# A change to a kernel

A Trainium2 kernel in raw Bass. Each change is traced through the code before it is run; then its result is given, and at the end why.

## The inputs

The reference program's inputs, by name, type and shape:

~~~text
x: float32 [64, 128, 128]
ctx_512: float32 [64, 120, 64]
L0_xattn_Wq: float32 [128, 128]
L0_xattn_Wkv: float32 [256, 64]
L0_xattn_Wo: float32 [128, 128]
L0_ffn_Wr: float32 [8, 128]
L0_ffn_br: float32 [8]
L0_ffn_W1: float32 [8, 512, 128]
L0_ffn_b1: float32 [8, 512]
L0_ffn_W2: float32 [8, 128, 512]
L0_ffn_b2: float32 [8, 128]
L1_xattn_ln1_g: float32 [128]
L1_xattn_ln1_b: float32 [128]
L1_xattn_ln2_g: float32 [128]
L1_xattn_ln2_b: float32 [128]
L1_xattn_a1_wq: float32 [16, 128, 32]
L1_xattn_a1_wk: float32 [16, 128, 32]
L1_xattn_a1_wv: float32 [16, 128, 32]
L1_xattn_a1_li1_w: float32 [512, 128]
L1_xattn_a1_li1_b: float32 [128]
L1_xattn_a1_lnx_g: float32 [128]
L1_xattn_a1_lnx_b: float32 [128]
L1_xattn_a1_lny_g: float32 [128]
L1_xattn_a1_lny_b: float32 [128]
L1_xattn_a1_ln3_g: float32 [128]
L1_xattn_a1_ln3_b: float32 [128]
L1_xattn_a1_li2_w: float32 [128, 512]
L1_xattn_a1_li2_b: float32 [512]
L1_xattn_a1_li3_w: float32 [512, 128]
L1_xattn_a1_li3_b: float32 [128]
L1_xattn_a2_wq: float32 [16, 128, 32]
L1_xattn_a2_wk: float32 [16, 64, 32]
L1_xattn_a2_wv: float32 [16, 64, 32]
L1_xattn_a2_li1_w: float32 [512, 128]
L1_xattn_a2_li1_b: float32 [128]
L1_xattn_a2_lnx_g: float32 [128]
L1_xattn_a2_lnx_b: float32 [128]
L1_xattn_a2_lny_g: float32 [64]
L1_xattn_a2_lny_b: float32 [64]
L1_xattn_a2_ln3_g: float32 [128]
L1_xattn_a2_ln3_b: float32 [128]
L1_xattn_a2_li2_w: float32 [128, 512]
L1_xattn_a2_li2_b: float32 [512]
L1_xattn_a2_li3_w: float32 [512, 128]
L1_xattn_a2_li3_b: float32 [128]
L1_ffn_router_w: float32 [128, 64]
L1_ffn_w1: float32 [64, 128, 128]
L1_ffn_w2: float32 [64, 64, 128]
~~~

## The kernel

This version passes the check below. Parts that the changes do not touch are left out, as marked.

~~~python
import concourse.bass as bass
from concourse import mybir
from contextlib import ExitStack
F32 = mybir.dt.float32
BF16 = mybir.dt.bfloat16
I32 = mybir.dt.int32
U32 = mybir.dt.uint32
ALU = mybir.AluOpType
ACT = mybir.ActivationFunctionType
AX = mybir.AxisListType
P = 128
TOK = 128
CTX = 120
LAT = 64
HEADS = 16
# ... lines 16 to 21 stand in the diff
EPS = 1e-5
def positive(n):
    return not isinstance(n, int) or n > 0
# ... lines 25 to 31 left out
def build_program(nc, t, out, NB=64):
    NTOK = NB * TOK
    TILES0 = NB + E0
# ... lines 35 to 39 left out
    xs_d = nc.dram_tensor("xs_d", (SLOTS0, P), F32).ap()
    y0_d = nc.dram_tensor("y0_d", (NTOK, P), F32).ap()
    list0_d = nc.dram_tensor("list0_d", (SLOTS0, 1), I32).ap()
# ... lines 43 to 46 left out
    with ctx:
        def sb(name, shape, dt=F32):
            return ctx.enter_context(nc.sbuf_tensor(name, shape, dt))
        def sem(name):
            return ctx.enter_context(nc.semaphore(name))
        xres = sb("xres", [P, NB, P])
        ctx_sb = sb("ctx_sb", [CTX, NB, LAT])
        pover = sb("pover", [P, NB, E1])
        big = sb("big", [P, 12288])
# ... lines 56 to 62 left out
        cst_i = sb("cst_i", [P, CSTI_WIDTH], I32)
        ident = cst[:, 0:128]
# ... lines 65 to 69 left out
        tilenum = cst[0:1, 238:238 + TILES0]
        dimcol = cst[:, 318:446].rearrange("p (g m) -> p g m", g=NG)
        kone = cst[:, 446:450]
# ... lines 73 to 85 stand in the diff
        wq, wk, wv, li1, li2, li3 = ([sb(f"{n}{a}", [P, 512]) for a in (1, 2)]
                                     for n in ("wq", "wk", "wv", "li1", "li2", "li3"))
        b2c = [sb(f"b2c{a}", [P, 4]) for a in (1, 2)]
        li1b, li3b, g_ln, b_ln = ([sb(f"{n}{a}", [P, P]) for a in (1, 2)]
                                  for n in ("li1b", "li3b", "g_ln", "b_ln"))
# ... lines 91 to 97 stand in the diff
        pTm = sb("pTm", [P, 2, 512])
        rd = sb("rd", [P, HEADS])
        rdx = sb("rdx", [P, 2 * P])
        rS = sb("rS", [P, 512])
        oT = sb("oT", [P, 2, 512])
# ... lines 103 to 108 left out
        denT = sb("denT", [P, 512])
# ... lines 110 to 112 left out
        shared = sb("shared", [P, 1024])
        xxb = shared[:, 0:512].rearrange("p (u d) -> p u d", d=P)
# ... lines 115 to 121 stand in the diff
        z3T = sb("z3T", [P, P])
        xnS = sb("xnS", [P, 2, P])
        xnT = sb("xnT", [P, P])
        st_h, st_x, st_c, st_3, st_n = (sb(n, [P, 10]) for n in
                                        ("st_h", "st_x", "st_c", "st_3", "st_n"))
        lg = sb("lg", [P, E1])
        v8 = sb("v8", [P, 8])
        i8 = sb("i8", [P, 8], U32)
# ... lines 130 to 138 left out
        mask_b = sb("mask_b", [P, E1], BF16)
        mask_f = sb("mask_f", [P, E1])
        count0 = sb("count0", [P, E0])
        count1 = sb("count1", [P, E1])
        pos = sb("pos", [P, E1])
        posw = sb("posw", [P, E1])
# ... lines 145 to 150 stand in the diff
        RING = 8
        RC = 8
        ids = denT[:, 0:TILES0].bitcast(I32)
# ... lines 154 to 167 left out
        etile_i = sb("etile_i", [1, TILES0], I32)
        base_i = sb("base_i", [1, TILES0], I32)
        filled_i = sb("filled_i", [1, E0], I32)
# ... lines 171 to 177 stand in the diff
        nm_part = [nm.rearrange("p (g k) -> p g k", g=NG)[:, :, 4 * k:4 * k + 4] for k in range(3)]
        nm_up = nm.bitcast(BF16).rearrange("p (k o) -> p k o", o=2)[:, :, 1]
        nm_upper = [nm_up.rearrange("p (g k) -> p g k", g=NG)[:, :, 4 * k:4 * k + 4] for k in range(2)]
# ... lines 181 to 193 left out
        bank += [ctx.enter_context(nc.psum_tensor(f"bank{i}", [P, 512], F32)) for i in range(4, 8)]
        obank, dbank = bank[4], bank[5]
        m0, m1 = bank[6], bank[7]
# ... lines 197 to 201 left out
        s_made = sem("s_made")
        s_init = sem("s_init")
        s_c0 = sem("s_c0")
# ... lines 205 to 211 stand in the diff
        s_scoreT, s_pexp, s_pmask = sem("s_scoreT"), sem("s_pexp"), sem("s_pmask")
        s_den, s_denT = sem("s_den"), sem("s_denT")
        s_val, s_oTb = sem("s_val"), sem("s_oTb")
        s_hvar, s_hrstd = sem("s_hvar"), sem("s_hrstd")
        s_xvar, s_xrstd = sem("s_xvar"), sem("s_xrstd")
        s_csix, s_cvar, s_crstd = sem("s_csix"), sem("s_cvar"), sem("s_crstd")
        s_hadd, s_nadd, s_cadd = sem("s_hadd"), sem("s_nadd"), sem("s_cadd")
# ... lines 219 to 227 left out
        s_li1 = sem("s_li1")
# ... lines 229 to 238 left out
        s_nvar, s_nrstd = sem("s_nvar"), sem("s_nrstd")
        s_xn, s_xnt, s_xnT = sem("s_xn"), sem("s_xnt"), sem("s_xnT")
        s_lgps = sem("s_lgps")
        s_lg = sem("s_lg")
# ... lines 243 to 245 left out
        s_cum = sem("s_cum")
        s_pos = sem("s_pos")
        s_cumr = sem("s_cumr")
        s_dest = sem("s_dest")
        s_sc = [sem("s_sc_even"), sem("s_sc_odd")]
        s_sc1 = [sem("s_sc1_even"), sem("s_sc1_odd")]
        s_map, s_filled, s_pad = sem("s_map"), sem("s_filled"), sem("s_pad")
        s_wS = sem("s_wS")
        s_ids = [sem(f"s_ids{k}") for k in range(RING)]
        s_g = [sem(f"s_g{k}") for k in range(RING)]
        s_gt, s_gT = sem("s_gt"), sem("s_gT")
        s_hps, s_h = sem("s_hps"), sem("s_h")
        s_htr, s_hT = sem("s_htr"), sem("s_hT")
        s_yps, s_y = sem("s_yps"), sem("s_y")
        s_ysc = [sem(f"s_ysc{k}") for k in range(RING)]
        s_w1 = sem("s_w1")
        s_xpay = sem("s_xpay")
        s_init1 = sem("s_init1")
        s_sil = sem("s_sil")
# ... lines 265 to 273 left out
        NINIT = -(-(SLOTS0 // P) // P)
        class Work:
# ... lines 276 to 282 left out
            def n(self, each, k=0):
                return self.i * (self.per * each) + ((self.base + self.off) * each + k)
# ... lines 285 to 290 left out
            def pair(self, each):
                return self.i * each + self.first // 2 * each
# ... lines 293 to 322 left out
        def slot_uses(i, k, d):
            return i + (k - d) // RING
        block = ctx.enter_context(nc.Block())
        @block.sync
        def _(sp):
# ... lines 328 to 381 left out
            def half_a(at):
# ... lines 383 to 389 left out
                if u:
                    sp.dma_start(c_rows[u.batch], zeros4).then_inc(s_c0, 16)
# ... lines 392 to 403 left out
            for e in range(E0):
                at = sp.value_load(filled_i[0:1, e:e + 1], min_val=0, max_val=E0 * REGION0)
                n = 9 if e == E0 - 1 else 1
                sp.dma_start(xs_d[bass.ds(at, n * P), :].rearrange("(p a) d -> p a d", a=n),
                             zeros[:, :].unsqueeze(1).to_broadcast([P, n, P])).then_inc(s_pad, 16)
            for s in range(2):
                sp.wait_ge(s_sc[s], 32 * (NB // 2))
            sp.wait_ge(s_map, 1)
            sp.wait_ge(s_pad, 16 * E0)
            def tile_ids(i, k, more):
                j = i * RING + k
                at = sp.value_load(base_i[0:1, bass.ds(j, 1)], min_val=0, max_val=SLOTS0 - P)
                if positive(n := i * 32):
                    sp.wait_ge(s_ids[k], n)
                    sp.nop(nofuse=True)
                sp.dma_start(ids[:, j:j + 1], list0_d[bass.ds(at, P), :]).then_inc(s_ids[k], 16)
                if positive(n := j + 1 - RING):
                    sp.wait_ge(s_gt, n)
                    sp.nop(nofuse=True)
                sp.dma_start(xg[:, k, :], xs_d[bass.ds(at, P), :]).then_inc(s_ids[k], 16)
            ring_rounds(sp, TILES0, tile_ids, lambda last: None)
            for k in range(RING):
                sp.wait_ge(s_ysc[k], 16 * (TILES0 // RING))
            sp.wait_ge(s_y, TILES0)
            def half_b(at):
                y, t3 = at(4), at(-3)
                if y and y.a == 0:
                    if positive(n := y.b(1, -1)):
                        sp.wait_ge(s_x2, n)
                        sp.nop(nofuse=True)
                    sp.dma_start(yb[:, y.bs, :], y0_d[bass.ds(y.batch * P, P), :])\
                        .then_inc(s_y0[y.bs], 16)
# ... lines 436 to 441 left out
            for s in range(2):
                sp.wait_ge(s_sc1[s], 64 * (NB // 2))
            def load_rows1(j):
                if positive(n := j // RING):
                    sp.wait_ge(s_ysc[j % RING], 16 * (TILES0 // RING + n))
                    sp.nop(nofuse=True)
                sp.dma_start(xg1[:, j % RING, :], xs1_v[:, j, :]).then_inc(s_g[j % RING], 16)
            for j in range(RING):
                load_rows1(j)
# ... lines 451 to 459 left out
                sp.wait_ge(s_yld[k], 16 * (E1 // RING))
            for q in range(2):
                sp.dma_start(y127[E1 * q:E1 * q + E1, :], y127_d).then_inc(s_y127d, 16)
            for k in range(RING):
                sp.wait_ge(s_ysc[k], 16 * ((TILES0 + E1) // RING))
            c_v4 = c_d.rearrange("(t k) d -> t k d", k=TOPK)
            def load_c(i, k):
                if positive(n := (i * RC + k) - RC + 1):
                    sp.wait_ge(s_cs, n)
                    sp.nop(nofuse=True)
                sp.dma_start(cb[k].rearrange("p (k d) -> p k d", k=TOPK),
                             c_v4[bass.ds((i * RC + k) * P, P), :, :]).then_inc(s_cld[k], 16)
# ... lines 472 to 488 left out
        def _(pe):
            mm, tr = nc.tensor.matmul, nc.tensor.transpose
            def router_logits(v, b, w, n):
                pe.wait_ge(s_xnT, v.gb(1, 1))
                mm(b[:, 0:n], xnT[:, :], w[:, :], start=True, stop=True).then_inc(s_lgps, 1)
            def router_counts(v, b, n):
                pe.wait_ge(s_mask, v.gb(1, 1))
                mm(b[:, 0:n], ltri[:, :], mask_b[:, 0:n], start=True, stop=True)
                mm(b[:, n:2 * n], onesb[:, :], mask_b[:, 0:n], start=True, stop=True)\
                    .then_inc(s_cum, 1)
            pe.wait_ge(s_const, 80)
            pe.wait_ge(s_load0, 16 * 6)
            pe.wait_ge(s_made, 4)
            pe.wait_ge(s_x[0], 32)
            def score_rows_a(u):
# ... lines 504 to 506 left out
                for k in range(2):
                    if positive(n := u.n(2, k - 1)):
                        pe.wait_ge(s_aexp, n)
# ... lines 510 to 516 left out
            def score_columns_a(u):
                s = u.slot
                pe.wait_ge(s_anmT, u.n(1, 1))
                for j in range(4):
                    q = j // 2
                    for g in range(NG):
                        r = slice(32 * g, 32 * g + 32)
                        last = mm(core[0:CTX, g, j * P:(j + 1) * P], kT2[r, s, j * CTX:(j + 1) * CTX],
                                  qT[r, s, q * P:(q + 1) * P], start=True, stop=True)
# ... lines 526 to 545 stand in the diff
                if t3:
                    pe.wait_ge(s_res, t3.n(1, 1))
                if h:
                    pe.wait_ge(s_z, h.n(1, 1))
                    tr(m0[:, 0:P], zS[:, :], ident)
                    tr(m0[0:LAT, P:P + CTX], ctx_sb[:, h.batch, :], ident[0:CTX, 0:CTX]).then_inc(s_ht, 1)
                if u:
# ... lines 553 to 573 stand in the diff
                        pe.wait_ge(s_oT, t2.n(1, 1))
                    tr(obank[:, 0:P], nma[:, 0:P], ident)
                    tr(obank[:, P:2 * P], nma[:, 16:P + 16], ident).then_inc(s_anmt, 1)
                if t2:
# ... lines 578 to 596 stand in the diff
            def tokens_in(u, q):
# ... lines 598 to 604 left out
                tr(bank[q][:, 0:P], xg1[:, k, 0:P] if u.base else xg[:, k, :], ident).then_inc(s_gt, 1)
# ... lines 606 to 646 left out
            def score_rows(u):
                s, T = u.slot, u.T
# ... lines 649 to 665 left out
            def values_b(t):
                s, T = t.slot, t.T
# ... lines 668 to 677 left out
            def score_columns(u):
                s, T = u.slot, u.T
# ... lines 680 to 691 left out
            def half_b(at):
                u, t, t2, t3, t4, t6, h = (at(0), at(-1), at(-2), at(-3), at(-4), at(-6), at(1))
# ... lines 694 to 828 left out
        def _(act):
            af = nc.scalar.activation
            act.wait_ge(s_x[0], 32)
            def half_a(at):
                u, t, t3, h = at(0), at(-1), at(-3), at(1)
                if h:
# ... lines 835 to 849 stand in the diff
                    last.then_inc(s_k, 1)
                if u:
                    act.wait_ge(s_acols, u.n(1, 1))
                    for k in range(2):
                        dst = pTmb[k][0:CTX, :, :] if u.slot else pTb[0:CTX, 2 * k:2 * k + 2, :]
                        af(dst, core[0:CTX, 2 * k:2 * k + 2, :], ACT.Exp).then_inc(s_aexp, 1)
# ... lines 856 to 863 stand in the diff
            pipeline_a(act, half_a)
# ... lines 865 to 898 left out
            def half_b(at):
                u, t2, t4, t5, h = at(0), at(-2), at(-4), at(-5), at(1)
# ... lines 901 to 958 left out
            def last_slot(u, k, q):
                act.wait_ge(s_y, u.count(1, 1))
                af(ylast[96:128, k, :], bank[6 + q][96:128, 0:P], ACT.Copy).then_inc(s_yl, 1)
# ... lines 962 to 977 left out
        def _(pool):
            g_ = nc.gpsimd
            def rstd(st, added, n, rows=P, a=1.0, c=EPS):
                g_.tensor_scalar(st[0:rows, 8:9], st[0:rows, 7:8], a, c, ALU.mult, ALU.add).then_inc(added, 1)
                pool.wait_ge(added, n)
                pool.nop(nofuse=True)
                return g_.tensor_tensor(st[0:rows, 9:10], st[0:rows, 8:9], neghalf[0:rows, :], ALU.pow)
            def normalise(dst, src, st, rows=P):
                return g_.tensor_scalar(dst, src, st[0:rows, 6:7], st[0:rows, 9:10],
                                        ALU.subtract, ALU.mult)
            pool.wait_ge(s_const, 80)
            def half_a(at):
                t2, t5, h2 = at(-2), at(-5), at(2)
                if h2:
# ... lines 992 to 1021 stand in the diff
                pool.nop(nofuse=True)
                g_.indirect_dma_start(out=dst, out_offset=bass.IndirectOffsetOnAxis(
                    ap=at.bitcast(U32), axis=0), in_=src[:, k, :], in_offset=None,
                    bounds_check=dst.shape[0] - 1, oob_is_err=False)\
                    .then_inc(s_ysc[k], 16)
            def context_roots(g):
# ... lines 1028 to 1030 left out
                g_.tensor_scalar(crs[:, b], cstat[:, b, 1], 1.0, EPS, ALU.mult, ALU.add).then_inc(s_cadd, 1)
# ... lines 1032 to 1055 left out
            def scatter_pick(v, k):
                if v and v.a:
# ... lines 1058 to 1060 left out
                    g_.indirect_dma_start(out=xs1_d, out_offset=bass.IndirectOffsetOnAxis(
                        ap=dest[:, v.bs, k:k + 1], axis=0), in_=xpay[:, v.bs, k, :],
                        in_offset=None, bounds_check=SLOTS1 - 1, oob_is_err=False)\
                        .then_inc(s_sc1[v.bs], 16)
            def half_b(at):
                u, t, t2, t3, t6, t7, t8, h2 = (at(0), at(-1), at(-2), at(-3), at(-6), at(-7),
# ... lines 1067 to 1112 left out
                if t:
                    pool.wait_ge(s_3var, t.l(1, 1))
                    pool.nop(nofuse=True)
                    rstd(st_3, s_3add, t.l(1, 1)).then_inc(s_3rstd, 1)
# ... lines 1117 to 1119 left out
            def step_c(i, k):
# ... lines 1121 to 1126 left out
                g_.tensor_tensor(csum2[:, k % 2, 0:256], cb[k][:, 0:256], cb[k][:, 256:512],
                                 ALU.add).then_inc(s_cs, 1)
# ... lines 1129 to 1131 left out
        def _(dve):
            v_ = nc.vector
            def after():
                dve.drain()
            def copy(o, i):
                return v_.tensor_copy(o, i)
            def norm_stats(st, src, done, rows=P):
                v_.bn_stats(st[0:rows, 0:6], src)
                after()
                v_.bn_aggr(st[0:rows, 6:8], st[0:rows, 0:6]).then_inc(done, 1)
            def normalise(dst, src, st, rows=P):
                return v_.tensor_scalar(dst, src, st[0:rows, 6:7], st[0:rows, 9:10],
                                        ALU.subtract, ALU.mult)
            v_.memset(zeros[:, :], 0.0).then_inc(s_made, 1)
            v_.memset(onesb[:, :], 1.0)
# ... lines 1147 to 1185 stand in the diff
                    dve.nop(nofuse=True)
                    last = v_.tensor_reduce(nma[:, 16:P + 16].rearrange("p (g k) -> p g k", g=NG)[:, 2 * k:2 * k + 2, 0:4],
# ... lines 1188 to 1191 left out
            def add_maxima_a(u):
                dve.wait_ge(s_anmt, u.n(1, 1))
# ... lines 1194 to 1245 stand in the diff
            v_.tensor_tensor(nt_f[:, :], count0[0:1, :], cst[0:1, 224:232], ALU.subtract)
            after()
# ... lines 1248 to 1268 left out
            copy(etile_i[:, :], etile[:, :]).then_inc(s_map, 1)
# ... lines 1270 to 1278 left out
            def hidden0(u, q):
# ... lines 1280 to 1282 left out
                v_.tensor_scalar(hidT[u.r % 4][:, 0:P], bank[4 + q][:, 0:P],
                                 w1S[:, u.r % 4, 512:513], 0.0, ALU.add, ALU.max).then_inc(s_h, 1)
# ... lines 1285 to 1289 left out
            def context_six(b):
                v_.bn_stats(six[b % 4][0:CTX, 0:6], ctx_sb[:, b, :]).then_inc(s_csix, 1)
# ... lines 1292 to 1303 left out
            def tile0(i, k, more):
# ... lines 1305 to 1309 left out
                if j < NB:
                    context_stats(j)
                if earlier(i, k, 2):
                    if positive(n := slot_uses(i, k, 2) * 16):
                        dve.wait_ge(s_ysc[(k - 2) % RING], n)
                        dve.nop(nofuse=True)
                    result0(u.shift(-2), (k - 2) % RING)
                if j + 2 < TILES0:
                    tokens_T(u.shift(2), k % 2)
                if j >= TILES0 - NB:
                    context_rows(j - TILES0 + NB)
            def end0(last):
                for k in (RING - 2, RING - 1):
                    dve.wait_ge(s_ysc[k], last * 16)
                    result0(Unit(0, last, RING, k), k)
            for k in range(2):
                tokens_T(Unit(0, 0, RING, k), k)
            ring_rounds(dve, TILES0, tile0, end0)
            def first_rows(h):
                s, b = h.bs, h.batch
                dve.wait_ge(s_y0[s], h.pair(16) + 16)
                v_.tensor_tensor(xres[:, b, :], xres[:, b, :], yb[:, s, :], ALU.add).then_inc(s_x2, 1)
            def first_stats(h):
                if h.a == 0:
                    dve.wait_ge(s_x2, h.b(1, 1))
                    v_.bn_stats(st_h[:, 0:6], xres[:, h.batch, :]).then_inc(s_ln, 1)
                else:
                    v_.bn_stats(st_h[:, 0:6], xp[:, h.bs, :]).then_inc(s_ln, 1)
            def first_mean(h):
                dve.wait_ge(s_ln, h.l(4, 1))
                v_.bn_aggr(st_h[:, 6:8], st_h[:, 0:6]).then_inc(s_hvar, 1)
            def centre(h):
                src = xp[:, h.bs, :] if h.a else xres[:, h.batch, :]
                dve.wait_ge(s_hvar, h.n(1, 1))
                v_.scalar_tensor_tensor(tmp[:, :], src, st_h[:, 6:7], g_ln[h.a][:, :],
                                        ALU.subtract, ALU.mult).then_inc(s_ln, 1)
            def second_rows(h):
# ... lines 1347 to 1350 left out
                v_.scalar_tensor_tensor(xx[:, :], tmp[:, :], st_h[:, 9:10], b_ln[h.a][:, :],
                                        ALU.mult, ALU.add).then_inc(s_ln, 1)
            def second_stats(h):
                dve.wait_ge(s_ln, h.l(4, 3))
                v_.bn_stats(st_x[:, 0:6], xx[:, :]).then_inc(s_ln, 1)
            def second_mean(h):
                dve.wait_ge(s_ln, h.l(4, 4))
                v_.bn_aggr(st_x[:, 6:8], st_x[:, 0:6]).then_inc(s_xvar, 1)
# ... lines 1359 to 1421 left out
            def row_maxima(u):
                T = u.T
# ... lines 1424 to 1432 left out
            def half_b(at):
                u, t, t2, t3, t4, t5, t6 = (at(0), at(-1), at(-2), at(-3), at(-4), at(-5), at(-6))
                h2 = at(2)
                t4, t5, t6 = (v if v and v.a else None for v in (t4, t5, t6))
# ... lines 1437 to 1506 left out
                if t3 and t3.a:
                    dve.wait_ge(s_nrstd, t3.gb(1, 1))
                    if positive(n := t3.b(1, -1)):
                        dve.wait_ge(s_xpay, n)
                    v_.scalar_tensor_tensor(xnS[:, t3.bs, :], xres[:, t3.batch, :], st_n[:, 6:7],
                                            st_n[:, 9:10].to_broadcast([P, P]),
                                            ALU.subtract, ALU.mult).then_inc(s_xn, 1)
                if t:
                    dve.wait_ge(s_li1, t.n(1, 1))
# ... lines 1516 to 1523 left out
                    v_.bn_aggr(st_3[:, 6:8], st_3[:, 0:6]).then_inc(s_3var, 1)
            pipeline_b(dve, half_b)
            def gate(u, q):
# ... lines 1527 to 1529 left out
                v_.tensor_tensor(glu[:, q, q * I1:(q + 1) * I1], bank[2 + q][:, I1:2 * I1], silu[:, q, 0:I1],
                                 ALU.mult).then_inc(s_h, 1)
            def over_T(j):
                dve.wait_ge(s_pot, j + 1)
                copy(pover[:, 2 * j:2 * j + 2, :].rearrange("p b e -> p (b e)"), bank[1][:, P:2 * P])\
                    .then_inc(s_poT, 1)
            def result1(i, k, d):
                u, k = Unit(TILES0, i, RING, k - d), (k - d) % RING
                dve.wait_ge(s_yps, u.count(1, 1))
                dve.wait_ge(s_ysc[k], slot_uses(i, u.r, 0) * 16 + 16 * (TILES0 // RING))
                dve.nop(nofuse=True)
                v_.tensor_scalar(yS1[:, k, :], bank[6 + k % 2][:, 0:P], xg1[:, k, P + 1:P + 2], None,
                                 ALU.mult).then_inc(s_y, 1)
            def tile1(i, k, more):
                u = Unit(TILES0, i, RING, k)
# ... lines 1545 to 1559 left out
            def step_c(i, k):
# ... lines 1561 to 1563 left out
                v_.tensor_tensor(acc[:, k, :],
                                 xres[:, bass.ds(i * RC + k, 1), :].rearrange("p o d -> p (o d)"),
                                 bank[2 + q][:, 0:P], ALU.add).then_inc(s_acc, 1)
# ... lines 1567 to 1571 left out
                v_.tensor_tensor(outS[:, k, :], acc[:, k, :], acc2[:, k, :], ALU.add)\
                    .then_inc(s_fin, 1)
# ... lines 1574 to 1580 stand in the diff
    p = np.arange(P)
    c[:, 0:128] = np.eye(P)
# ... lines 1583 to 1595 left out
        c[:, 962 + k] = (p // 16) % 2 == k
# ... lines 1597 to 1606 stand in the diff
    o = {"x": a["x"], "ctx": a["ctx_512"]}
    NB = a["x"].shape[0]
    o["cst"], o["cst_i"] = constants(np, NB)
# ... lines 1610 to 1616 stand in the diff
    o["w2T0"] = c(a["L0_ffn_W2"].reshape(E0, P, 4, P).transpose(3, 0, 2, 1))
    o["b10"] = c(a["L0_ffn_b1"].reshape(E0, 4, P).transpose(2, 0, 1))
# ... lines 1619 to 1639 left out
def kernel(**inputs):
# ... lines 1641 to 1645 left out
    NB = a["x"].shape[0]
# ... lines 1647 to 1653 left out
~~~

## The check

Each version is built for the chip and then run in the instruction-level simulator with its race detector on. The run must end, and the outputs must be finite and agree with the reference within bounds. A version can fail by a data race, a semaphore race, a deadlock, NaN or inf, wrong values, a read of memory that it has not written, or a refusal by the build. The simulator fills memory that was never written with NaN and refuses most reads of bytes that still belong to an earlier tile. The race detector takes semaphore waits and drains, with what follows from them, as order. Queue order serves between TensorE's matmuls and transposes, except in the row-tile case below; on another engine it does not order a compute instruction's write after an earlier compute instruction's read, whatever the distance. It also counts as data races, when nothing orders them, two engines on one PSUM bank and 32-partition quadrant, reads included; two matmuls from different row tiles of one tiling mode into one bank and quadrant; and two Pool instructions in which different Q7 cores both read or both write the same 16 partitions, the cores being counted from each operand's start partition. A wait on an engine's compute instruction covers its earlier compute instructions. Most reads of SBUF or PSUM bytes last written under another tensor's name are refused, padding included.

## Change 1, to the kernel above

~~~diff
--- before.py
+++ after.py
@@ -16,6 +16,7 @@
 NG = 4
 D0 = 8
 D1 = 32
+VSLOT, VGROUP = 544, 144
 E0, FF0 = 8, 512
 E1, TOPK, CAP, I1 = 64, 4, 128, 64
 SCALE = float(D1) ** -0.5
@@ -73,13 +74,13 @@
         qmask = cst[:, 450:452]
         padlist0 = cst_i[:, 0:128]
         padlist1 = cst_i[:, 128:256]
-        tokid = cst_i[:, 256:258]
+        tokid = cst_i[:, 256:260]
         ltri = sb("ltri", [P, P], BF16)
         onesb = sb("onesb", [P, P], BF16)
         zeros = sb("zeros", [P, P])
         wqT0 = sb("wqT0", [P, P])
         wkvT0 = sb("wkvT0", [LAT, 2 * P])
-        woT0 = sb("woT0", [P, P])
+        woT0 = big[:, 10752:10752 + 2 * P]
         wrT0 = sb("wrT0", [P, E0])
         br0 = sb("br0", [P, E0])
         rw1 = sb("rw1", [P, E1])
@@ -91,7 +92,7 @@
         cols = sb("cols", [P, 2, 6])
         qT = sb("qT", [P, 2, 512])
         kbd = sb("kbd", [P, NG, 512])
-        v_all = sb("vS", [P, 1024 + 32])
+        v_all = sb("vS", [P, VSLOT + 4 * VGROUP])
         vS = v_all[:, 0:1024].rearrange("p (a w) -> p a w", a=2)
         prob = sb("prob", [P, 2, 512])
         pT = sb("pT", [P, 2, 512])
@@ -115,7 +116,7 @@
         hT = shared[:, 512:1024]
         xo = sb("xo", [P, P])
         ss = sb("ss", [P, 2, P])
-        ssa = woT0
+        ssa = sb("ssa", [P, P])
         ssb = zeros
         xp = sb("xp", [P, 2, P])
         z3 = sb("z3", [P, P])
@@ -145,6 +146,7 @@
         over = sb("over", [P, E1])
         dest_f = sb("dest_f", [P, 4])
         dest = sb("dest", [P, 2, 4], U32)
+        dest0 = sb("dest0", [P, 4], U32)
         xpay = sb("xpay", [P, 2, TOPK, P + 2])
         pay = xpay[:, :, :, P:P + 2]
         pay_i = xpay[:, :, :, :].bitcast(I32)[:, :, :, P:P + 2]
@@ -171,7 +173,7 @@
         kT2 = pTm
         pTb = kbd
         pTmb = (prob, pT)
-        xnR = big[:, 11776:11776 + 4 * P].rearrange("p (u d) -> p u d", d=P)
+        xnR = big[:, 11008:11008 + 8 * P].rearrange("p (u d) -> p u d", d=P)
         nm = rdx[:, 0:P]
         nma = rdx[:, 0:P + 16]
         nmT = rdx[:, P:2 * P]
@@ -205,7 +207,8 @@
         s_q, s_k, s_v = sem("s_q"), sem("s_k"), sem("s_v")
         s_ascore, s_anm, s_anmt, s_anmT = sem("s_ascore"), sem("s_anm"), sem("s_anmt"), sem("s_anmT")
         s_acols, s_aexp = sem("s_acols"), sem("s_aexp")
-        s_aden, s_adenT, s_aval = sem("s_aden"), sem("s_adenT"), sem("s_aval")
+        s_aval, s_arec = sem("s_aval"), sem("s_arec")
+        s_hst, s_nst, s_apick, s_apos = sem("s_hst"), sem("s_nst"), sem("s_apick"), sem("s_apos")
         s_oT = sem("s_oT")
         s_res = sem("s_res")
         s_score, s_nm, s_nmt, s_nmT = sem("s_score"), sem("s_nm"), sem("s_nmt"), sem("s_nmT")
@@ -526,20 +529,14 @@
                 last.then_inc(s_acols, 1)
             def weights_a(t, g):
                 return pTmb[g // 2][0:CTX, g % 2, :] if t.slot else pTb[0:CTX, g, :]
-            def denominators_a(t):
-                pe.wait_ge(s_aexp, t.n(2, 2))
-                for g in range(NG):
-                    for j in range(4):
-                        last = mm(dbank[32 * j:32 * j + 32, 0:P], dimcol[0:CTX, g, :],
-                                  weights_a(t, g)[:, j * P:(j + 1) * P], start=(g == 0), stop=(g == 3))
-                last.then_inc(s_aden, 1)
             def values_a(t):
                 pe.wait_ge(s_v, t.n(1, 1))
                 for g in range(NG):
                     for j in range(4):
-                        last = mm(obank[32 * j:32 * j + 32, 0:P],
-                                  vS[0:CTX, t.slot, (4 * g + j) * 32:(4 * g + j + 1) * 32],
-                                  weights_a(t, g)[:, j * P:(j + 1) * P], start=(g == 0), stop=(g == 3))
+                        at_v = VSLOT * t.slot + VGROUP * g - 16 * (g % 2) + 32 * j
+                        last = mm(obank[32 * j:32 * j + 32, g // 2 * P:g // 2 * P + P],
+                                  v_all[0:CTX, at_v:at_v + 32],
+                                  weights_a(t, g)[:, j * P:(j + 1) * P], start=(g % 2 == 0), stop=(g % 2 == 1))
                 last.then_inc(s_aval, 1)
             def half_a(at):
                 u, t, t2, t3, t4, t5, h = (at(0), at(-1), at(-2), at(-3), at(-4), at(-5), at(1))
@@ -553,21 +550,22 @@
                     score_rows_a(u)
                 if h:
                     pe.wait_ge(s_zT, h.n(1, 1))
+                if t3:
+                    pe.wait_ge(s_xn, t3.n(1, 1))
+                    tr(m0[:, 256:384], xnR[:, t3.batch % 8, :], ident).then_inc(s_xnt, 1)
+                if h:
                     if u:
                         pe.wait_ge(s_v, u.n(1, 1))
                     mm(m1[:, 0:P], wqT0[:, :], zT[:, :], start=True, stop=True)
                     mm(m1[:, P:P + CTX], wkvT0[:, 0:P], cT[:, :], start=True, stop=True)
                     mm(m1[0:CTX, 256:384], cT[:, :], wkvT0[:, P:2 * P], start=True, stop=True)\
                         .then_inc(s_qps, 1)
-                if t3:
-                    pe.wait_ge(s_xn, t3.n(1, 1))
-                    tr(m0[:, 256:384], xnR[:, t3.batch % 4, :], ident).then_inc(s_xnt, 1)
                 if t4:
                     pe.wait_ge(s_lg, t4.n(1, 1))
                 if t5:
                     pe.wait_ge(s_cumr, t5.n(1, 1))
-                if t:
-                    denominators_a(t)
+                if t3:
+                    router_logits(t3, dbank, wrT0, E0)
                 if u:
                     pe.wait_ge(s_anm, u.n(1, 1))
                     if t2:
@@ -578,19 +576,15 @@
                     pe.wait_ge(s_oT, t2.n(1, 1))
                     if t3:
                         pe.wait_ge(s_xnT, t3.n(1, 1))
-                    mm(m0[:, 0:P], oT[:, t2.slot, 0:P], woT0[:, :], start=True, stop=True)\
+                    mm(m0[:, 0:P], oT[:, t2.slot, 0:P], woT0[:, 0:P], start=True, stop=False)
+                    mm(m0[:, 0:P], oT[:, t2.slot, P:2 * P], woT0[:, P:2 * P], start=False, stop=True)\
                         .then_inc(s_li1, 1)
+                if t4:
+                    router_counts(t4, dbank[:, P:2 * P], E0)
                 if u:
                     score_columns_a(u)
                 if t:
                     values_a(t)
-                if t and (t3 or t4):
-                    pe.wait_ge(s_adenT, t.n(1, 1))
-                if t3:
-                    pe.wait_ge(s_xnT, t3.n(1, 1))
-                    router_logits(t3, dbank, wrT0, E0)
-                if t4:
-                    router_counts(t4, dbank[:, P:2 * P], E0)
             pipeline_a(pe, half_a, before_loop=lambda: pe.wait_ge(s_x[1], 32))
             pe.wait_ge(s_map, 1)
             pe.wait_ge(s_ffnw, 288)
@@ -835,15 +829,15 @@
                     act.wait_ge(s_ht, h.n(1, 1))
                     af(cT[:, :], m0[0:LAT, P:P + CTX], ACT.Copy)
                     af(zT[:, :], m0[:, 0:P], ACT.Copy).then_inc(s_zT, 1)
+                if t3:
+                    act.wait_ge(s_xnt, t3.n(1, 1))
+                    af(xnT[:, :], m0[:, 256:384], ACT.Copy).then_inc(s_xnT, 1)
+                if h:
                     act.wait_ge(s_qps, h.n(1, 1))
                     for q in range(2):
                         last = af(qT[:, h.slot, q * P:(q + 1) * P], m1[:, 0:P], ACT.Identity,
                                   bias=zeros[:, 0:1], scale=qmask[:, q:q + 1])
                     last.then_inc(s_q, 1)
-                if t3:
-                    act.wait_ge(s_xnt, t3.n(1, 1))
-                    af(xnT[:, :], m0[:, 256:384], ACT.Copy).then_inc(s_xnT, 1)
-                if h:
                     for j in range(4):
                         last = af(kT2[:, h.slot, j * CTX:(j + 1) * CTX], m1[:, P:P + CTX], ACT.Identity,
                                   bias=kone[:, j:j + 1], scale=kmask[:, j:j + 1])
@@ -856,8 +850,8 @@
                 if h:
                     if t:
                         act.wait_ge(s_aval, t.n(1, 1))
-                    at_v = 512 * h.slot
-                    af(v_all[0:CTX, at_v:at_v + 544].rearrange("p (g w) -> p g w", g=NG)[:, :, 0:P]
+                    at_v = VSLOT * h.slot
+                    af(v_all[0:CTX, at_v:at_v + 4 * VGROUP].rearrange("p (g w) -> p g w", g=NG)[:, :, 0:P]
                        .rearrange("p g (j c) -> p g j c", j=4)[:, :, :, 0:D0],
                        m1[0:CTX, 256:384].rearrange("p (g j d) -> p g j d", g=NG, j=4), ACT.Copy)\
                         .then_inc(s_v, 1)
@@ -992,30 +986,30 @@
                     pool.wait_ge(s_hvar, h2.n(1, 1))
                     pool.nop(nofuse=True)
                     rstd(st_h, s_hadd, h2.n(1, 1)).then_inc(s_hrstd, 1)
+                if t2:
+                    pool.wait_ge(s_nvar, t2.n(1, 1))
+                    pool.nop(nofuse=True)
+                    rstd(st_n, s_nadd, t2.n(1, 1)).then_inc(s_nrstd, 1)
+                    pool.wait_ge(s_nrstd, t2.n(1, 1))
+                    pool.nop(nofuse=True)
+                    if positive(n := t2.pair(32) - 96):
+                        pool.wait_ge(s_sc[t2.bs], n)
+                        pool.nop(nofuse=True)
+                    if positive(n := t2.n(1, -1)):
+                        pool.wait_ge(s_xnt, n)
+                        pool.nop(nofuse=True)
+                    normalise(xnR[:, t2.batch % 8, :], xres[:, t2.batch, :], st_n).then_inc(s_xn, 1)
                 if t5:
                     if t5.off == 0 and isinstance(t5.i, int):
                         pool.wait_ge(s_init, 16 * NINIT)
                     pool.wait_ge(s_dest, t5.n(1, 1))
                     pool.nop(nofuse=True)
                     g_.indirect_dma_start(out=list0_d, out_offset=bass.IndirectOffsetOnAxis(
-                        ap=dest[:, t5.bs, 0:1], axis=0), in_=tokid[:, t5.bs:t5.bs + 1],
+                        ap=dest0[:, t5.batch % 4:t5.batch % 4 + 1], axis=0), in_=tokid[:, t5.batch % 4:t5.batch % 4 + 1],
                         in_offset=None).then_inc(s_sc[t5.bs], 16)
                     g_.indirect_dma_start(out=xs_d, out_offset=bass.IndirectOffsetOnAxis(
-                        ap=dest[:, t5.bs, 0:1], axis=0), in_=xnR[:, t5.batch % 4, :],
+                        ap=dest0[:, t5.batch % 4:t5.batch % 4 + 1], axis=0), in_=xnR[:, t5.batch % 8, :],
                         in_offset=None).then_inc(s_sc[t5.bs], 16)
-                if t2:
-                    pool.wait_ge(s_nvar, t2.n(1, 1))
-                    pool.nop(nofuse=True)
-                    rstd(st_n, s_nadd, t2.n(1, 1)).then_inc(s_nrstd, 1)
-                    pool.wait_ge(s_nrstd, t2.n(1, 1))
-                    pool.nop(nofuse=True)
-                    if positive(n := t2.pair(32) - 32):
-                        pool.wait_ge(s_sc[t2.bs], n)
-                        pool.nop(nofuse=True)
-                    if positive(n := t2.n(1, -1)):
-                        pool.wait_ge(s_xnt, n)
-                        pool.nop(nofuse=True)
-                    normalise(xnR[:, t2.batch % 4, :], xres[:, t2.batch, :], st_n).then_inc(s_xn, 1)
             pipeline_a(pool, half_a)
             def scatter(u, k, dst, at, src):
                 pool.wait_ge(s_y, u.count(1, 1))
@@ -1147,39 +1141,49 @@
             v_.memset(count1[:, :], 0.0)
             v_.memset(nma, 0.0)
             v_.memset(v_all[:, :], 0.0).then_inc(s_made, 1)
+            dve.wait_ge(s_made, 2)
+            for s in range(2):
+                v_.memset(v_all[:, VSLOT * s:VSLOT * s + 4 * VGROUP].rearrange("p (g w) -> p g w", g=NG)[:, :, 0:P]
+                          .rearrange("p g (j c) -> p g j c", j=4)[:, :, :, D0:D0 + 1], 1.0)
             dve.wait_ge(s_const, 80)
             copy(count0[:, :], slot0)
             copy(pickb[:, :, :], rS[:, :].rearrange("p (c t) -> p c t", c=4))
             copy(identb[:, :], ident)
             copy(ltri[:, :], xx[:, :]).then_inc(s_made, 1)
             for s in range(2):
-                copy(pay_i[:, s, :, 0], cst_i[:, 258 + 4 * s:262 + 4 * s])
+                copy(pay_i[:, s, :, 0], cst_i[:, 260 + 4 * s:264 + 4 * s])
             dve.wait_ge(s_load0, 16 * 6)
             v_.tensor_scalar(wqT0[:, :], wqT0[:, :], float(D0) ** -0.5, None, ALU.mult)\
                 .then_inc(s_made, 1)
             dve.wait_ge(s_x[0], 32)
-            def choose_a(v):
+            def top_a(v):
                 dve.wait_ge(s_lg, v.n(1, 1))
                 dve.nop(nofuse=True)
-                v_.max(out=v8[:, :], in_=lg[:, 0:E0])
-                after()
-                v_.max_index(i8[:, :], v8[:, :], lg[:, 0:E0])
-                after()
+                v_.max(out=v8[:, :], in_=lg[:, 0:E0]).then_inc(s_apick, 1)
+            def index_a(v):
+                dve.wait_ge(s_apick, v.n(2, 1))
+                dve.nop(nofuse=True)
+                v_.max_index(i8[:, :], v8[:, :], lg[:, 0:E0]).then_inc(s_apick, 1)
+            def mask_a(v):
+                dve.wait_ge(s_apick, v.n(2, 2))
                 v_.tensor_tensor(mask_b[:, 0:E0], iota64[:, 0:E0], i8[:, 0:1].to_broadcast([P, E0]),
                                  ALU.is_equal).then_inc(s_mask, 1)
-            def dest_a(v):
-                s = v.bs
-                dve.wait_ge(s_cum, v.n(1, 1))
-                v_.tensor_tensor(pos[:, 0:E0], dbank[:, P:P + E0], count0[:, :], ALU.add)
-                after()
+            def positions_a(v):
+                v_.tensor_tensor(pos[:, 0:E0], dbank[:, P:P + E0], count0[:, :], ALU.add).then_inc(s_apos, 1)
+            def counts_a(v):
+                dve.wait_ge(s_apos, v.n(2, 1))
                 v_.tensor_tensor(count0[:, :], dbank[:, P + E0:P + 2 * E0], count0[:, :], ALU.add)\
                     .then_inc(s_cumr, 1)
-                v_.tensor_tensor(posw[:, 0:E0], pos[:, 0:E0], mask_b[:, 0:E0], ALU.mult)
-                if positive(n := v.pair(32)):
-                    dve.wait_ge(s_sc[s], n)
-                v_.tensor_scalar(tokid[:, s:s + 1], tokid[:, s:s + 1], 2.0 * P, None, ALU.add)
-                after()
-                v_.tensor_reduce(dest[:, s, 0:1], posw[:, 0:E0], AX.X, ALU.max).then_inc(s_dest, 1)
+            def weighted_a(v):
+                v_.tensor_tensor(posw[:, 0:E0], pos[:, 0:E0], mask_b[:, 0:E0], ALU.mult).then_inc(s_apos, 1)
+            def tokens_a(v):
+                s = v.batch % 4
+                if positive(n := v.pair(32) - 32):
+                    dve.wait_ge(s_sc[v.bs], n)
+                v_.tensor_scalar(tokid[:, s:s + 1], tokid[:, s:s + 1], 4.0 * P, None, ALU.add)
+            def dest_a(v):
+                dve.wait_ge(s_apos, v.n(2, 2))
+                v_.tensor_reduce(dest0[:, v.batch % 4:v.batch % 4 + 1], posw[:, 0:E0], AX.X, ALU.max).then_inc(s_dest, 1)
             def maxima_a(u):
                 for k in range(2):
                     dve.wait_ge(s_ascore, u.n(2, k + 1))
@@ -1194,52 +1198,78 @@
                 dve.wait_ge(s_q, u.n(1, 1))
                 v_.tensor_tensor(qT[:, u.slot, 0:2 * P], qT[:, u.slot, 0:2 * P], obank[:, 0:2 * P], ALU.add)\
                     .then_inc(s_anmT, 1)
+            def denominators_a(t):
+                dve.wait_ge(s_aval, t.n(1, 1))
+                v_.transpose(out=denT[:, 0:2 * P], in_=obank[:, 0:2 * P]).then_inc(s_arec, 1)
             def reciprocals_a(t):
-                dve.wait_ge(s_aden, t.n(1, 1))
-                v_.transpose(out=denT[:, 0:P], in_=dbank[:, 0:P]).then_inc(s_adenT, 1)
-                after()
-                v_.reciprocal(rd[:, :].rearrange("p (b g) -> p b g", b=4),
-                              denT[:, 0:P].rearrange("p (b g x) -> p b g x", b=4, g=NG)[:, :, :, 0])
-                after()
-                v_.transpose(out=rS[:, 0:P].rearrange("p (h x) -> p h x", x=D0),
-                             in_=rd[:, :].unsqueeze(2).to_broadcast([P, HEADS, D0]))
+                dve.wait_ge(s_arec, t.n(3, 1))
+                v_.reciprocal(rd[:, :], denT[:, 0:2 * P].rearrange("p (m x) -> p m x", x=2 * D0)[:, :, D0])\
+                    .then_inc(s_arec, 1)
+            def spread_a(t):
+                dve.wait_ge(s_arec, t.n(3, 2))
+                v_.transpose(out=rS[:, 0:2 * P].rearrange("p (h x) -> p h x", x=2 * D0),
+                             in_=rd[:, :].unsqueeze(2).to_broadcast([P, HEADS, 2 * D0])).then_inc(s_arec, 1)
+            def attended_a(t):
+                dve.wait_ge(s_arec, t.n(3, 3))
+                v_.tensor_tensor(oT[:, t.slot, 0:2 * P], obank[:, 0:2 * P], rS[:, 0:2 * P], ALU.mult)\
+                    .then_inc(s_oT, 1)
             def half_a(at):
                 u, t, t2, t3, t4, h2 = at(0), at(-1), at(-2), at(-3), at(-4), at(2)
                 if u:
                     maxima_a(u)
                 if h2:
-                    norm_stats(st_h, xres[:, h2.batch, :], s_hvar)
+                    v_.bn_stats(st_h[:, 0:6], xres[:, h2.batch, :]).then_inc(s_hst, 1)
                 if u:
                     add_maxima_a(u)
-                if t:
-                    reciprocals_a(t)
+                if h2:
+                    dve.wait_ge(s_hst, h2.n(1, 1))
+                    v_.bn_aggr(st_h[:, 6:8], st_h[:, 0:6]).then_inc(s_hvar, 1)
+                if t2:
+                    dve.wait_ge(s_li1, t2.n(1, 1))
+                    v_.tensor_tensor(xres[:, t2.batch, :], xres[:, t2.batch, :], m0[:, 0:P], ALU.add)\
+                        .then_inc(s_res, 1)
+                if t4:
+                    dve.wait_ge(s_cum, t4.n(1, 1))
+                if t3:
+                    dve.wait_ge(s_lgps, t3.n(1, 1))
+                    v_.tensor_tensor(lg[:, 0:E0], dbank[:, 0:E0], br0[:, :], ALU.add).then_inc(s_lg, 1)
+                if t4:
+                    positions_a(t4)
+                if t2:
+                    if t3:
+                        dve.wait_ge(s_xn, t3.n(1, 1))
+                    dve.wait_ge(s_res, t2.n(1, 1))
+                    v_.bn_stats(st_n[:, 0:6], xres[:, t2.batch, :]).then_inc(s_nst, 1)
+                if t4:
+                    counts_a(t4)
+                if t3:
+                    top_a(t3)
+                if t4:
+                    weighted_a(t4)
+                if t2:
+                    dve.wait_ge(s_nst, t2.n(1, 1))
+                    v_.bn_aggr(st_n[:, 6:8], st_n[:, 0:6]).then_inc(s_nvar, 1)
+                if t3:
+                    index_a(t3)
                 if h2:
                     dve.wait_ge(s_hrstd, h2.n(1, 1))
                     if positive(n := h2.n(1, 0)):
                         dve.wait_ge(s_ht, n)
                     normalise(zS[:, :], xres[:, h2.batch, :], st_h).then_inc(s_z, 1)
+                if t:
+                    denominators_a(t)
+                if t3:
+                    mask_a(t3)
+                if t:
+                    reciprocals_a(t)
                 if t4:
-                    choose_a(t4)
-                if t2:
-                    dve.wait_ge(s_li1, t2.n(1, 1))
-                    v_.tensor_tensor(xres[:, t2.batch, :], xres[:, t2.batch, :], m0[:, 0:P], ALU.add)\
-                        .then_inc(s_res, 1)
-                    if t3:
-                        dve.wait_ge(s_xn, t3.n(1, 1))
-                    after()
-                    norm_stats(st_n, xres[:, t2.batch, :], s_nvar)
+                    tokens_a(t4)
                 if t:
-                    after()
-                    dve.wait_ge(s_aval, t.n(1, 1))
-                    v_.tensor_tensor(oT[:, t.slot, 0:P], obank[:, 0:P], rS[:, 0:P], ALU.mult)\
-                        .then_inc(s_oT, 1)
-                if t3:
-                    dve.wait_ge(s_lgps, t3.n(1, 1))
-                    if t4:
-                        dve.wait_ge(s_cum, t4.n(1, 1))
-                    v_.tensor_tensor(lg[:, 0:E0], dbank[:, 0:E0], br0[:, :], ALU.add).then_inc(s_lg, 1)
+                    spread_a(t)
                 if t4:
                     dest_a(t4)
+                if t:
+                    attended_a(t)
             pipeline_a(dve, half_a, before_loop=lambda: dve.wait_ge(s_x[1], 32))
             after()
             copy(filled_i[:, :], count0[0:1, :]).then_inc(s_filled, 1)
@@ -1574,7 +1604,7 @@
             for j in range(NB):
                 step_c(j // RC, j % RC)
 CST_WIDTH = 238 + 80 + 512 + 128 + 6
-CSTI_WIDTH = 256 + 2 + 8
+CSTI_WIDTH = 256 + 4 + 8
 def constants(np, NB):
     ntok = NB * TOK
     c = np.zeros((P, CST_WIDTH), np.float32)
@@ -1597,10 +1627,11 @@
     n = np.zeros((P, CSTI_WIDTH), np.int32)
     n[:, 0:128] = ntok + np.arange(P)
     n[:, 128:256:2] = (TOPK * ntok + p)[:, None]
+    for s in range(4):
+        n[:, 256 + s] = p + TOK * s - 4 * TOK
     for s in range(2):
-        n[:, 256 + s] = p + TOK * s - 2 * TOK
         for k in range(TOPK):
-            n[:, 258 + 4 * s + k] = (p + TOK * s - 2 * TOK) * TOPK + k
+            n[:, 260 + 4 * s + k] = (p + TOK * s - 2 * TOK) * TOPK + k
     return c, n
 def layouts(np, a):
     c = np.ascontiguousarray
@@ -1610,7 +1641,9 @@
     o["ltri"] = np.triu(np.ones((P, P), np.float32), 1)
     o["wqT0"] = c(a["L0_xattn_Wq"].T)
     o["wkvT0"] = c(a["L0_xattn_Wkv"].T)
-    o["woT0"] = c(a["L0_xattn_Wo"].T.reshape(4, 4, D0, P).transpose(1, 0, 2, 3).reshape(P, P))
+    wo = np.zeros((4, 2, 2 * D0, 2, P), np.float32)
+    wo[:, :, 0:D0] = a["L0_xattn_Wo"].T.reshape(2, 2, 4, D0, P).transpose(2, 1, 3, 0, 4)
+    o["woT0"] = wo.reshape(P, 2 * P)
     o["wrT0"] = c(a["L0_ffn_Wr"].T)
     o["br0"] = a["L0_ffn_br"]
     o["w1T0"] = c(a["L0_ffn_W1"].transpose(2, 0, 1))
~~~

### Trace

1. Diff in order.
 - `VSLOT, VGROUP = 544, 144`; `tokid` grows from 2 to 4 columns.
 - `woT0` moves into `big` 10752:11008; `ssa` gets its own tensor.
 - `v_all` grows from 1056 to 1120 columns; `dest0` [P,4] is new.
 - `xnR` becomes 8 slots at `big` 11008:12032.
 - Semaphores `s_aden`/`s_adenT` go; `s_arec`, `s_hst`, `s_nst`, `s_apick`, `s_apos` come.
 - PE: `denominators_a` goes, `values_a` writes 256 columns of `obank`, the output projection takes two matmuls, router work moves earlier.
 - ACT: `xnT` copy moves ahead of `qT`; `v` is written with stride 144.
 - Pool: normalise for t2 goes before the scatters of t5; its wait becomes `pair(32) - 96`.
 - DVE: ones are set in `v_all`, helpers are split, and `tokens_a` waits `pair(32) - 32`.
 - Constants and the `woT0` layout follow.

2. `v_all` geometry. Slot 0 group 3 starts at 432; j=3 has values 528:536 and a one at 536. An odd group reads from 144g-16+32j, so g=3, j=3 reads 512:544, below slot 1 at 544. g=1, j=0 reads 128:160: zeros 128:144, values 144:152, one at 152. Slot 1's last read ends at 1088, within 1120. The overlap is exact and clean.

3. Who writes the ones? `s_made` is 1 after zeros and 2 after the `v_all` memset; the wait for 2 precedes the ones. PE waits `s_made` 4, whose producer follows them on DVE. Covered.

4. Values and denominators. Group g lands on rows 32j+16(g%2), column half g//2; its denominator is at row offset 8. The 32x32 transpose puts it at column 8 of each 16, read by `[:, :, D0]`, giving 16 values for `rd`. The spread repeats each 16 times and transposes back. `wo` is indexed (j, g%2, row, g//2, column), matching the two halves of `oT`, and its padding rows are zero. PSUM groups of even and odd g finish in turn, with g=0 and g=1 complete before g=2 opens. Values agree.

5. `dbank`: logits for t3 wait `s_lg` of t4 and `s_cumr` of t5, so the previous DVE reads are over. DVE waits `s_cum` of t4 and `s_lgps` of t3 before reading, and PE writes that bank no more in this trip. No bank conflict.

6. `m0` and `obank`: the t3 transpose follows the `s_zT` wait, the projection follows `s_xnT`, and the next trip waits `s_res`. `obank` transposes wait `s_oT` of t2; values follow `s_anmT`. These close.

7. DVE without drains. Does `mask_a(t3)` overwrite `mask_b` while `weighted_a(t4)` reads it? `mask_a` waits for `index_a`, issued after `weighted_a`; a wait covers earlier instructions. `pos` is covered by `s_apos` n(2,1) in `counts_a`; `rd` by `s_arec`; `rS` by `s_li1`, which follows `s_oT`. `bn_stats` writes `st_h` 0:6 while the earlier normalise reads 6:7 and 9:10, and `bn_aggr` waits a later instruction. Closed.

8. Deadlock: DVE's early `s_cum` t4 wait needs PE past `s_oT` t2 and `s_mask` t4, both from the previous DVE trip, and past `s_anm`/`s_xnT`, whose producers do not wait for it. No cycle appears.

9. Memory: growth is about 280 bytes a partition; the total cannot be formed. Whether hidden users of `big` touch 10752:11776 in phase A is in lines left out. `tokid` starts at p+128s-512 and adds 512, so batch 5 gives p+640: correct.

10. Scatter semaphores. Each batch adds 32 to `s_sc[b%2]` by two DMAs. The former DVE wait was `pair(32)`: for batch v, everything through v-2, and scatter v could issue only after `s_dest` of v. The count was always all that had been issued. The former Pool wait at t2=b, `pair(32)-32`, covered through b-4, also the newest same-parity scatter issued then.

11. New DVE wait, batch 4: 64-32 = 32, meant for batch 0's pair, since `dest0` and `tokid` column 0 are reused. Can batch 2's pair be in flight? Pool issues it after `s_dest` reaches 3, which DVE gives two trips before `tokens_a(4)`. DVE's wait for batch 2 was for 0, thus skipped. Pool's own waits up to there are `pair(32)-96`, not positive before batch 8. So nothing printed makes batch 0's DMAs complete before batch 2's are issued. The value 32 can be made of one DMA of batch 0 and one of batch 2.

12. New Pool wait, batch 8: 128-96 = 32, meant for batch 0. Issued same-parity scatters at that point are 0, 2 and 4. Has another wait already settled batch 0? Pool's scatter of batch 4 followed `s_dest` of 4, after the DVE wait of step 11, itself ambiguous. A middle trip, DVE batch 20: wait 288, with batch 16 and batch 18 both possibly outstanding; the same picture.

13. Does queue order rescue it? The DMA page of the Trainium skill says two DMAs through one engine and queue are not ordered in completion, and that with two in flight on one semaphore a count can be reached by the later one's early increments; it asks for one semaphore per in-flight slot. Four slots of `dest0`/`tokid` and eight of `xnR` still share two semaphores. The suspicion stays open and becomes the finding.

14. Weighing. Layout, PSUM and DVE orders close. What remains is the under-full wait on `s_sc` at the fifth batch, which increments of different scatters can meet. The forecast is a semaphore race, with the reservation that the detector might count scatters on one Pool queue as ordered; the hidden use of `big` is a smaller doubt.

Verdict before the run: it fails with a semaphore race (chance of passing: 32 in 100).

### Result

The version failed with a semaphore race.

~~~text
SemaphoreRace: DVE (I-46198) waits for semaphore $194 s_sc_even >= 32, which can be met by Pool (I-36513) (incremented it to 16), Pool (I-36516) (incremented it to 32) and also by Pool (I-36563) (incremented it to 48), Pool (I-36566) (incremented it to 64): on hardware the wait may pass after either.
~~~

## Trying a fix

Step 11 found it: DVE's `s_sc_even` >= 32 is meant for batch 0's increments (16, 32), but batch 2's (48, 64) can supply part. Ordering each Pool pair behind the same parity's previous pair settles both slot waits, needs no new semaphore and keeps DVE's `pair(32) - 32`.

~~~diff
--- before.py
+++ after.py
@@ -1003,4 +1003,7 @@
                     if t5.off == 0 and isinstance(t5.i, int):
                         pool.wait_ge(s_init, 16 * NINIT)
+                    if positive(n := t5.pair(32)):
+                        pool.wait_ge(s_sc[t5.bs], n)
+                        pool.nop(nofuse=True)
                     pool.wait_ge(s_dest, t5.n(1, 1))
                     pool.nop(nofuse=True)
~~~

For batch 2 the new wait is 32, all that batch 0 issued, so 48 and 64 come after 16 and 32. The same holds for every later pair, and for the lag of `pair(32) - 96` on `xnR`. Pool waits only for DMAs already issued, so no deadlock is added, and no memory or semaphore. The remaining doubt is a second fault hidden by this one, such as a use of `big` in a left-out line. Chance of passing: 85 in 100.

The patched version passed the check.

The pass confirms the wait on `s_sc[t5.bs]` for `t5.pair(32)`; the patched version was not run on a chip. It is a cure: each parity's pair is complete before its next is issued. It gives up overlap of same-parity pairs, and Pool's later instructions stand behind that wait. DVE keeps its looser one. A semaphore per slot would keep the overlap. No run tested the `xnR` wait alone.

## Why change 1 failed

An increment that a wait did not count is safe when it is ordered after the wait or after the counted increments. The message applies that rule, and the Trainium skill's DMA page agrees: two DMAs in flight on one semaphore can fill the count early. Before the change, DVE's `v.pair(32)` wait stood before `s_dest`, so each parity had one pair in flight. A chip could thus overwrite column 0 of `tokid` while a DMA engine has still to read its share of it for batch 0's scatter (not run).

The trace in hindsight. Step 11 decided it, and step 13 tied it to the DMA page. The arithmetic of steps 2, 9 and 12 holds on a recount: `v_all` has 544 + 576 = 1120 columns, slot 1's last read ends at 1088, growth is 280 bytes, and batch 20 gives 320 - 32 = 288, nine even batches through 16. The result settles step 14's reservation: the detector does not take one Pool queue as ordering the scatters' completion. Step 9 left the hidden users of `big` open; the patched version leaves `woT0` and `xnR` where the change put them and passes, so that doubt did not come true in this check.

To carry over. When a change adds buffer slots and loosens a DMA wait to let more transfers fly, count the transfers that can be outstanding on each semaphore at every wait; slots sharing one semaphore make a partial count ambiguous unless the later transfers are ordered after the wait or after the counted ones.
